# A change to a kernel

A Trainium2 kernel in Tile. Each change is traced through the code before it is run; then its result is given, and at the end why.

## The inputs

The reference program's inputs, by name, type and shape:

~~~text
x: float32 [8, 112, 256]
ctx_512: float32 [8, 375, 128]
L0_attn_Wih_q: float32 [1024, 256]
L0_attn_Whh_q: float32 [1024, 256]
L0_attn_b_q: float32 [1024]
L0_attn_Wih_k: float32 [1024, 256]
L0_attn_Whh_k: float32 [1024, 256]
L0_attn_b_k: float32 [1024]
L0_attn_Wq1: float32 [64, 256]
L0_attn_bq1: float32 [64]
L0_attn_Wq2: float32 [1024, 64]
L0_attn_bq2: float32 [1024]
L0_attn_Wk1: float32 [64, 256]
L0_attn_bk1: float32 [64]
L0_attn_Wk2: float32 [256, 64]
L0_attn_bk2: float32 [256]
L0_attn_Wv: float32 [256, 256]
L0_attn_bv: float32 [256]
L0_attn_Wo: float32 [256, 1024]
L0_xattn_Wq: float32 [256, 256]
L0_xattn_bq: float32 [256]
L0_xattn_Wk: float32 [128, 256]
L0_xattn_bk: float32 [256]
L0_xattn_Wv: float32 [128, 256]
L0_xattn_bv: float32 [256]
L0_ffn_w_gate: int32 [768, 256]
L0_ffn_w_up: int32 [768, 256]
L0_ffn_w_down: int32 [256, 768]
L1_attn_Wq: float32 [256, 256]
L1_attn_bq: float32 [256]
L1_attn_Wk: float32 [256, 256]
L1_attn_bk: float32 [256]
L1_attn_Wv: float32 [256, 256]
L1_attn_bv: float32 [256]
L1_attn_Wo: float32 [256, 256]
L1_attn_bo: float32 [256]
L1_xattn_Wq: float32 [256, 256]
L1_xattn_bq: float32 [256]
L1_xattn_Wk: float32 [128, 256]
L1_xattn_bk: float32 [256]
L1_xattn_Wv: float32 [128, 256]
L1_xattn_bv: float32 [256]
L1_xattn_Wo: float32 [256, 256]
L1_xattn_bo: float32 [256]
L1_ffn_gate_w: float32 [9, 256]
L1_ffn_dyn_gate_w: float32 [8, 128, 256]
L1_ffn_dyn_up_w: float32 [8, 128, 256]
L1_ffn_dyn_down_w: float32 [8, 256, 128]
L1_ffn_sh_gate_w: float32 [1, 512, 256]
L1_ffn_sh_up_w: float32 [1, 512, 256]
L1_ffn_sh_down_w: float32 [1, 256, 512]
L2_attn_Wq: float32 [256, 1024]
L2_attn_Wk: float32 [256, 512]
L2_attn_Wv: float32 [256, 512]
L2_attn_Wo: float32 [1024, 256]
L2_xattn_ln1_g: float32 [256]
L2_xattn_ln1_b: float32 [256]
L2_xattn_ln2_g: float32 [256]
L2_xattn_ln2_b: float32 [256]
L2_xattn_a1_wq: float32 [16, 256, 32]
L2_xattn_a1_wk: float32 [16, 256, 32]
L2_xattn_a1_wv: float32 [16, 256, 32]
L2_xattn_a1_li1_w: float32 [512, 256]
L2_xattn_a1_li1_b: float32 [256]
L2_xattn_a1_lnx_g: float32 [256]
L2_xattn_a1_lnx_b: float32 [256]
L2_xattn_a1_lny_g: float32 [256]
L2_xattn_a1_lny_b: float32 [256]
L2_xattn_a1_ln3_g: float32 [256]
L2_xattn_a1_ln3_b: float32 [256]
L2_xattn_a1_li2_w: float32 [256, 1024]
L2_xattn_a1_li2_b: float32 [1024]
L2_xattn_a1_li3_w: float32 [1024, 256]
L2_xattn_a1_li3_b: float32 [256]
L2_xattn_a2_wq: float32 [16, 256, 32]
L2_xattn_a2_wk: float32 [16, 128, 32]
L2_xattn_a2_wv: float32 [16, 128, 32]
L2_xattn_a2_li1_w: float32 [512, 256]
L2_xattn_a2_li1_b: float32 [256]
L2_xattn_a2_lnx_g: float32 [256]
L2_xattn_a2_lnx_b: float32 [256]
L2_xattn_a2_lny_g: float32 [128]
L2_xattn_a2_lny_b: float32 [128]
L2_xattn_a2_ln3_g: float32 [256]
L2_xattn_a2_ln3_b: float32 [256]
L2_xattn_a2_li2_w: float32 [256, 1024]
L2_xattn_a2_li2_b: float32 [1024]
L2_xattn_a2_li3_w: float32 [1024, 256]
L2_xattn_a2_li3_b: float32 [256]
L2_ffn_w1_w: float32 [1024, 256]
L2_ffn_w1_s: float32 [1024]
L2_ffn_w2_w: float32 [1024, 256]
L2_ffn_w2_s: float32 [1024]
L2_ffn_h1_w: float32 [1024, 1024]
L2_ffn_h1_s: float32 [1024]
L2_ffn_h2_w: float32 [1024, 1024]
L2_ffn_h2_s: float32 [1024]
L2_ffn_w3_w: float32 [256, 1024]
L2_ffn_w3_s: float32 [256]
L3_attn_Wp: float32 [256, 40]
L3_attn_bp: float32 [40]
L3_attn_Wv: float32 [256, 256]
L3_attn_Wo: float32 [256, 256]
L3_xattn_Wq: float32 [256, 256]
L3_xattn_Wkv: float32 [512, 128]
L3_xattn_Wo: float32 [256, 256]
L3_ffn_gate_w: float32 [1024, 256]
L3_ffn_up_w: float32 [1024, 256]
L3_ffn_down_w: float32 [256, 1024]
L3_ffn_s_in: float32 [1]
L3_ffn_s_in_down: float32 [1]
~~~

## The kernel

This version passes the check below. Parts that the changes do not touch are left out, as marked.

~~~python
from contextlib import ExitStack
import numpy as np
import concourse.bass as bass
import concourse.tile as tile
from concourse import bass_isa, mybir
from concourse._compat import with_exitstack
F32 = mybir.dt.float32
I32 = mybir.dt.int32
BF16 = mybir.dt.bfloat16
AF = mybir.ActivationFunctionType
ALU = mybir.AluOpType
AX = mybir.AxisListType
ET = mybir.EngineType
PSUM = bass.MemoryType.PSUM
P = 128
S, NB, D = 112, 8, 256
T = S * NB
HT = T // 2
HB = NB // 2
CTX, CH, NCH, DC = 375, 125, 3, 128
# ... lines 21 to 25 left out
def _fm(w):
    k, n = w.shape
    return w.reshape(k // P, P, n).transpose(1, 0, 2).reshape(P, -1)
def _col(v):
    return v.reshape(-1, P).T
def _row(v):
    return np.broadcast_to(v[None, :], (P, v.shape[0]))
def _spread(w, hd=16, to=32):
    k = w.shape[0]
    out = np.zeros((k, 16, to), w.dtype)
    out[:, :, :hd] = w.reshape(k, 16, hd)
    return out.reshape(k, 16 * to)
_SLOTS = [8 * (n // 2) + 2 * j + n % 2 for n in range(4) for j in range(4)]
def _slots(w):
    return w.reshape(-1, 16, 16)[:, _SLOTS].reshape(w.shape)
def _halves(w):
    out = np.zeros((w.shape[0], 4, 4, 2, 16), w.dtype)
    a = w.reshape(-1, 16, 16)[:, _SLOTS].reshape(-1, 4, 4, 16)
    for n in range(4):
        out[:, n, :, n % 2] = a[:, n]
    return out.reshape(-1, 512)
# ... lines 47 to 53 stand in the diff
    return w.reshape(2, 2, 4, 64, *rest).swapaxes(1, 2).reshape(1024, *rest)
def _down(w):
    return w.transpose(0, 2, 1).reshape(-1, D)
def _weights(inp):
    def g(layer):
        return lambda name: inp[f"{layer}_{name}"]
    a, xa, f = g("L0_attn"), g("L0_xattn"), g("L0_ffn")
    blobs = [
        [("l0a_ih_q", _fm(_gates(a("Wih_q")).T))],
        [("l0a_hh_q", _fm(_gates(a("Whh_q")).T))],
        [("l0a_ih_k", _fm(_gates(a("Wih_k")).T))],
        [("l0a_hh_k", _fm(_gates(a("Whh_k")).T))],
        [("l0a_b_q", _row(_gates(a("b_q")))), ("l0a_b_k", _row(_gates(a("b_k"))))],
        [
            ("l0a_wq2", _pairs(a("Wq2")).T),
            ("l0a_wk2", a("Wk2").T),
            ("l0a_wq1", _fm(a("Wq1").T)),
            ("l0a_wk1", _fm(a("Wk1").T)),
            ("l0a_bv", _row(a("bv"))),
        ],
        [
# ... lines 75 to 92 left out
    gate = np.concatenate([f("dyn_gate_w").reshape(-1, D), f("sh_gate_w").reshape(-1, D)]).T
    up = np.concatenate([f("dyn_up_w").reshape(-1, D), f("sh_up_w").reshape(-1, D)]).T
    down = np.concatenate([_down(f("dyn_down_w")), _down(f("sh_down_w"))])
# ... lines 96 to 115 left out
    for j in range(3):
        cols = slice(512 * j, 512 * j + 512)
        blobs.append([(f"l1f_gate{j}", _fm(gate[:, cols])), (f"l1f_up{j}", _fm(up[:, cols]))])
    for j in range(2):
        blobs.append([(f"l1f_down{j}", _fm(down[768 * j : 768 * j + 768]))])
# ... lines 121 to 127 left out
    def heads(w):
        return w.transpose(1, 0, 2).reshape(w.shape[1], -1)
# ... lines 130 to 160 left out
    for n in ("h1", "h2"):
        for j in range(4):
            blobs.append([(f"l2f_{n}_{j}", _fm(f(f"{n}_w")[256 * j : 256 * j + 256].T))])
    blobs.append([("l2f_w3", _fm(f("w3_w").T))])
    v2 = [(f"l2f_{n}_s", _col(f(f"{n}_s"))) for n in ("w1", "w2", "h1", "h2")]
    for pf in ("a1", "a2"):
        for n in ("lnx_g", "lnx_b", "lny_g", "lny_b", "ln3_g", "ln3_b", "li2_b"):
            v2.append((f"{pf}_{n}", _col(xa(f"{pf}_{n}"))))
# ... lines 169 to 180 left out
            ("l3x_wv", _slots(wkv[:, D:])),
            ("l2f_w3_s", _row(inp["L2_ffn_w3_s"])),
        ],
        [("l3x_wo", _fm(_spread(_slots(xa("Wo"))).T))],
    ]
    raw = [_fm(f("gate_w")), _fm(f("up_w")), _fm(f("down_w"))]
    v3 = [
        ("l3f_s_in", np.broadcast_to(f("s_in")[None, :], (P, 1))),
        ("l3f_s_in_down", np.broadcast_to(f("s_in_down")[None, :], (P, 1))),
    ]
    return blobs, ints, raw, v0 + v1 + v2 + v3
def _constants():
    f32 = np.float32
    i = np.arange(S)
    le = (i[:, None] <= i[None, :]).astype(f32)
    d = i[:, None] - i[None, :]
    k = np.where(np.abs(d) <= 3, np.exp(-(d.astype(f32) ** 2) / f32(2.0 * 0.4**2)), 0).astype(f32)
    local = k / (k.sum(axis=-1, keepdims=True) + f32(1e-10))
    inv = (1.0 / 10000.0 ** (np.arange(0, 128, 2, dtype=f32) / f32(128))).astype(f32)
    ang = np.outer(inv, i.astype(f32)).astype(f32)
# ... lines 201 to 207 stand in the diff
        ("causal", np.where(le.T > 0, f32(0), f32(NEG))),
        ("le", le),
        ("gt", 1 - le),
        ("localT", f32(1.0 - 0.6) * local.T),
        ("cos", np.concatenate([cos, cos])),
        ("sin", np.concatenate([sin, -sin])),
        ("ones", np.ones((S, S), f32)),
        ("pick", pick.reshape(P, 512)),
        ("sums", sums),
        ("first", np.broadcast_to(np.arange(8, 0, -1, dtype=f32)[None], (P, 8))),
    ]
def _lay(parts, cols=None):
    at, where = 0, {}
    width = cols or sum(a.shape[1] for _, a in parts)
    out = np.zeros((P, width), np.float32)
    for name, a in parts:
        assert a.dtype == np.float32, name
        out[: a.shape[0], at : at + a.shape[1]] = a
        where[name] = (at, *a.shape)
        at += a.shape[1]
    assert at <= width
    return out, where, at
def _pack(inp):
    blobs, ints, raw, vec = _weights(inp)
    laid = [_lay(b, COLS) for b in blobs]
    where = {n: (i, *w) for i, (_, ws, _) in enumerate(laid) for n, w in ws.items()}
    v, vw, _ = _lay(vec)
    c, cw, _ = _lay(_constants())
    arrays = {
        "in_x": np.ascontiguousarray(inp["x"]),
        "in_ctx": np.ascontiguousarray(inp["ctx_512"].reshape(NB * CTX, DC)),
        "in_ctxT": np.ascontiguousarray(inp["ctx_512"].reshape(NB * CTX, DC).T),
        "in_w": np.stack([a for a, _, _ in laid]),
        "in_wint": np.stack(ints),
        "in_wq": np.stack(raw),
# ... lines 243 to 245 left out
    return arrays, (where, [n for _, _, n in laid], vw, cw)
class _Ring:
    def __init__(self, nc, pool, src, where, used):
        self.nc, self.pool, self.src, self.where, self.used = nc, pool, src, where, used
        self.tiles, self.dead = [], 0
        self.load()
    def load(self):
        while len(self.tiles) < min(len(self.used), self.dead + NBUF):
# ... lines 254 to 257 left out
            self.tiles.append(t)
# ... lines 259 to 261 left out
    def __call__(self, name, k=None):
        i, at, rows, cols = self.where[name]
        assert self.dead <= i < len(self.tiles), name
        ap = self.tiles[i][:rows, at : at + cols]
        return ap if k is None else ap.rearrange("p (k n) -> p k n", k=k)
class _Kernel:
    def __init__(self, ctx, tc, args, plan):
# ... lines 269 to 271 left out
        pool = ctx.enter_context(tc.tile_pool(name="keep", bufs=1))
        self.small = ctx.enter_context(tc.tile_pool(name="small", bufs=4))
        ring = ctx.enter_context(tc.tile_pool(name="ring", bufs=NBUF))
# ... lines 275 to 278 left out
        nv, ncst = args["in_vec"].shape[1], args["in_const"].shape[1]
# ... lines 280 to 289 left out
    def c(self, name):
        at, rows, cols = self.cw[name]
        return self.cst[:rows, at : at + cols]
    def v(self, name, i=0):
        at, rows, _ = self.vw[name]
        return self.vec[:rows, at + i : at + i + 1]
    def t(self, pool, shape, tag, dt=F32):
        self.n += 1
        return pool.tile(shape, dt, tag=tag, name=f"{tag}_{self.n}")
    def cp(self, out, in_):
# ... lines 300 to 302 left out
        else:
            self.nc.scalar.copy(out, in_)
    def mm(self, out, pairs):
        for i, (lhsT, rhs) in enumerate(pairs):
# ... lines 307 to 333 left out
    def normalise(self, src, dst, rows=S, n=NB, twice=False):
        mv, rs = self.stats(src, rows, n, twice)
        for i in range(n):
            self.nc.vector.tensor_scalar(
                dst[:rows, i, :], src[:rows, i, :], mv[:rows, i, 0:1], rs[:, i : i + 1],
                ALU.subtract, ALU.mult,
            )
    def transposed(self, src, ps, evac, halves=(0, 1), tag="tr"):
        for half in halves:
            for kc in range(2):
                evac(self.turned(src, ps, kc, half, tag), kc, half)
    def ln_T(self, ps, half=None, tag="tr"):
        for h in (0, 1) if half is None else (half,):
            bs = slice(h * HB, (h + 1) * HB)
            self.normalise(self.x[:, bs, :], self.xn[:, bs, :], n=HB)
            for kc in range(2):
                self.cp(self.xnT[:, kc, h * HT : (h + 1) * HT], self.turned(self.xn, ps, kc, h, tag))
    def turned(self, src, ps, kc, half, tag="tr"):
        tp = self.t(ps, [P, 512], tag)
        for j in range(HB):
            self.nc.tensor.transpose(
                tp[:, j * S : (j + 1) * S],
                src[:S, half * HB + j, kc * P : (kc + 1) * P],
# ... lines 357 to 359 left out
    def tokens(self, b, src=None):
        src = self.xnT if src is None else src
        return [src[:, k, b * S : (b + 1) * S] for k in range(src.shape[1])]
    def add_to_x(self, b, ps, row=None):
        nc = self.nc
        if row is not None:
            nc.gpsimd.tensor_tensor(self.x[:S, b, :], self.x[:S, b, :], row[:S, :], ALU.add)
        nc.vector.tensor_tensor(self.x[:S, b, :], ps, self.x[:S, b, :], ALU.add)
    def softmax_rows(self, sc, work, heads, scale, mask=None):
# ... lines 369 to 372 left out
        if mask is not None:
# ... lines 374 to 376 left out
        nc.vector.tensor_tensor(e, src, mx[:, :, None].to_broadcast([S, heads, S]), ALU.subtract)
        nc.scalar.activation(e, e, AF.Exp, scale=scale)
        return e
    def heads_T(self, e, work, ps, heads, mask=None):
# ... lines 381 to 386 left out
        if mask is None:
# ... lines 388 to 391 left out
    def scores(self, ps, qk):
        sc = self.t(ps, [P, 512], "sc")
        for j, (q, k) in enumerate(qk):
            self.mm(sc[:S, j * S : (j + 1) * S], [(q, k)])
        return sc[:S, : len(qk) * S].rearrange("p (h t) -> p h t", h=len(qk))
    def out_T(self, o, work, ps, cols):
        n = cols // P
        oT = self.t(work, [P, n, S], "oT")
        for c0 in range(0, n, 4):
            m = min(4, n - c0)
            tp = self.t(ps, [P, 512], "tr")
            for j in range(m):
                c = c0 + j
                self.nc.tensor.transpose(
                    tp[:, j * S : (j + 1) * S], o[:S, c * P : (c + 1) * P], self.ident[:S, :S]
                )
            self.cp(oT[:, c0 : c0 + m, :], tp[:, : m * S].rearrange("p (c s) -> p c s", c=m))
        return [oT[:, c, :] for c in range(n)]
    def project(self, ps, b, o_T, wo):
        out = self.t(ps, [P, 512], "mm")[:S, :D]
        self.mm(out, [(o, wo[:, c, :]) for c, o in enumerate(o_T)])
        return out
    def self_psum(self, ctx):
        return ctx.enter_context(self.tc.tile_pool(name="ps_self", bufs=2, space=PSUM))
    def l0_attn(self):
        nc, tc, w = self.nc, self.tc, self.w
        with ExitStack() as outer:
            keep = outer.enter_context(tc.tile_pool(name="l0a", bufs=1))
# ... lines 420 to 426 stand in the diff
                wv = w("l0a_wv", 2)
                nc.gpsimd.memset(vv[:S, :, :, 64:65], 1.0)
                bv = w("l0a_bv").rearrange("p (h d) -> p h d", h=4)
                for b in range(NB):
                    pm = self.t(ps, [P, 512], "mm")[:S, :D]
                    self.mm(pm, [(x, wv[:, k, :]) for k, x in enumerate(self.tokens(b))])
                    nc.vector.tensor_tensor(
                        vv[:S, b, :, :64], pm.rearrange("p (h d) -> p h d", h=4), bv[:S], ALU.add
                    )
            self.l0_attend(hs, vv)
        w.done("l0a_bv")
    def ln_T_mm(self, ps, xs):
        self.normalise(self.x, self.xn)
        for half in range(2):
            for kc in range(2):
                tp = self.t(ps, [P, 512], "mm")
                for j in range(HB):
                    self.nc.tensor.transpose(
                        tp[:, j * S : (j + 1) * S],
                        self.xn[:S, half * HB + j, kc * P : (kc + 1) * P],
                        self.ident[:S, :S],
# ... lines 448 to 529 stand in the diff
        with ExitStack() as ctx:
            acts = ctx.enter_context(tc.tile_pool(name="l0a_q", bufs=1))
            work = ctx.enter_context(tc.tile_pool(name="l0a_w", bufs=2))
            ps = self.self_psum(ctx)
            for half in range(2):
                bs = slice(half * HB, (half + 1) * HB)
                hid = []
                for l, name in ((0, "q"), (1, "k")):
                    pm = self.t(ps, [P, 512], "mm")[:64, :HT]
                    w1 = w(f"l0a_w{name}1", 2)
                    self.mm(
                        pm,
                        [(w1[:, k, :], hs[:, :, l, k, bs].rearrange("p t b -> p b t")) for k in range(2)],
                    )
                    h = self.t(acts, [64, HT], f"hid{name}")
                    nc.scalar.activation(h, pm, AF.Relu, bias=self.v(f"l0a_b{name}1"))
                    hid.append(h)
                qT = self.t(acts, [P, 8, HT], "qT")
                kT = self.t(acts, [P, 2, HT], "kT")
                for out, h, n, name, scale in ((qT, hid[0], 8, "q", 0.125), (kT, hid[1], 2, "k", 1.0)):
                    w2 = w(f"l0a_w{name}2")
# ... lines 551 to 556 left out
                for j in range(HB):
                    b = half * HB + j
                    cols = slice(j * S, (j + 1) * S)
                    o = self.t(work, [P, 16, 64], "o")
                    for g in range(4):
                        r = slice((g % 2) * 64, (g % 2) * 64 + 64)
# ... lines 563 to 571 left out
                    oT = self.out_T(o.rearrange("p h d -> p (h d)"), work, ps, 1024)
                    self.add_to_x(b, self.project(ps, b, oT, wo))
    def divided(self, out, av, hd, factor=None):
        nc = self.nc
        n = out.shape[1]
        ri = self.t(self.small, [P, 16], "ri")[:S, :n]
        nc.vector.reciprocal(ri, av[:, :, hd])
        if factor is not None:
# ... lines 580 to 583 left out
    def l0_xattn(self):
        nc, tc, w = self.nc, self.tc, self.w
        with ExitStack() as ctx:
            acts = ctx.enter_context(tc.tile_pool(name="l0x", bufs=1))
            work = ctx.enter_context(tc.tile_pool(name="l0x_w", bufs=2))
            ps = ctx.enter_context(tc.tile_pool(name="ps_l0x", bufs=2, space=PSUM))
# ... lines 590 to 593 left out
            for half in range(2):
                cols = slice(half * HT, (half + 1) * HT)
# ... lines 596 to 599 left out
            for b in range(NB):
                cT = self.ctxT[:, b * CTX : (b + 1) * CTX]
                kT = self.t(work, [P, 2, CTX], "kT")
                for c in range(2):
                    pm = self.t(ps, [P, 512], "mm")[:, :CTX]
                    self.mm(pm, [(wk[:, c * P : (c + 1) * P], cT)])
                    nc.scalar.activation(kT[:, c, :], pm, AF.Identity, bias=self.v("l0x_bk", c))
                vb = self.t(work, [P, NCH, D], "vb")
                for c in range(NCH):
                    pm = self.t(ps, [P, 512], "mm")[:CH, :D]
                    self.mm(pm, [(cT[:, c * CH : (c + 1) * CH], wv)])
                    nc.vector.tensor_tensor(vb[:CH, c, :], pm, bv[:CH, :], ALU.add)
                sc = self.t(ps, [P, 512], "sc")[:S, :CTX]
                self.mm(sc, [(q, kT[:, c, :]) for c, q in enumerate(self.tokens(b, qT))])
# ... lines 614 to 616 left out
                nc.scalar.activation(e, sc, AF.Exp, bias=nm)
# ... lines 618 to 637 left out
    def l0_ffn(self):
        nc, tc = self.nc, self.tc
        with ExitStack() as ctx:
            wp = ctx.enter_context(tc.tile_pool(name="l0f_w", bufs=1))
            acts = ctx.enter_context(tc.tile_pool(name="l0f", bufs=2))
            ps = ctx.enter_context(tc.tile_pool(name="ps_l0f", bufs=2, space=PSUM))
            ws = []
            for i in range(3):
# ... lines 646 to 649 left out
                ws.append(wf)
# ... lines 651 to 653 left out
            for half in range(2):
                hT = self.t(acts, [P, 6, HT], "hT")
                for c in range(6):
                    gu = self.gate_up(ps, wg, wu, slice(c * P, (c + 1) * P), half)
                    sg = self.t(acts, [P, HT], "sg")
                    nc.scalar.activation(sg, gu[:, 0, :HT], AF.Silu)
                    nc.vector.tensor_tensor(hT[:, c, :], gu[:, 1, :HT], sg, ALU.mult)
                self.ffn_out(ps, hT, [wd[:, c, :] for c in range(6)], half)
    def gate_up(self, ps, wg, wu, cols, half):
        gu = self.t(ps, [P, 2, 512], "gu")
        toks = slice(half * HT, (half + 1) * HT)
        for i, m in enumerate((wg, wu)):
            self.mm(gu[:, i, :HT], [(m[:, k, cols], self.xnT[:, k, toks]) for k in range(2)])
        return gu
    def ffn_out(self, ps, hT, wd, half):
        for j in range(HB):
            pm = self.t(ps, [P, 512], "mm")[:S, :D]
            self.mm(pm, [(hT[:, c, j * S : (j + 1) * S], m) for c, m in enumerate(wd)])
            self.add_to_x(half * HB + j, pm)
    def head_scores(self, ps, q, k, hd):
        sc = [self.t(ps, [P, 512], f"s{j}")[:S, : 4 * S].rearrange("p (c t) -> p c t", c=4) for j in range(4)]
        for c in range(4):
            for j in range(4):
                r = slice(32 * j, 32 * j + hd)
                self.mm(sc[j][:, c, :], [(q(r, c), k(r, c))])
        return sc
    def shifts(self, sc, nm, at):
        for j in range(4):
            self.nc.vector.tensor_reduce(nm[:S, :, j, at], sc[j], AX.X, ALU.max, negate=True)
# ... lines 683 to 689 left out
    def weighted(self, ps, eT, vb):
        av = self.t(ps, [P, 512], "av")[:, : 4 * S].rearrange("p (c s) -> p c s", c=4)
        for c in range(4):
            for j in range(4):
                self.nc.tensor.matmul(
                    av[32 * j : 32 * j + 32, c, :], vb[:S, 4 * c + j, :], eT[j][:, c, :],
                    start=True, stop=True, skip_group_check=True,
                )
        return av
    def l1_attn(self):
# ... lines 700 to 702 left out
        with ExitStack() as ctx:
            acts = ctx.enter_context(tc.tile_pool(name="l1a", bufs=1))
            work = ctx.enter_context(tc.tile_pool(name="l1a_w", bufs=2))
            ps1 = ctx.enter_context(tc.tile_pool(name="ps1_l1a", bufs=1, space=PSUM))
            ps = ctx.enter_context(tc.tile_pool(name="ps_l1a", bufs=2, space=PSUM))
# ... lines 708 to 715 left out
            def query_key(half, c, which):
                cols = slice(half * HT, (half + 1) * HT)
# ... lines 718 to 721 left out
            def value(b):
                pm = self.t(ps, [P, 512], "mm")[:S, :D]
                self.mm(pm, [(x, wv[:, k, :]) for k, x in enumerate(self.tokens(b))])
# ... lines 725 to 728 left out
            def score(b):
                cols = slice(b * S, (b + 1) * S)
# ... lines 731 to 736 left out
            def exponent(b):
                cols = slice(b * S, (b + 1) * S)
                qa = qas.pop(b)
                sT = self.head_scores(ps1, lambda r, c: kT[r, c, cols], lambda r, c: qa[r, c, :], 17)
                eTs[b] = []
                for j in range(4):
                    eT = self.t(work, [P, 4, S], f"eT{j}")[:S]
                    nc.scalar.activation(eT, sT[j], AF.Exp)
                    eTs[b].append(eT)
            def attend(b):
                av = self.weighted(ps1, eTs.pop(b), vbs[b % 2])
                oTs[b] = self.t(work, [P, 4, S], "oT")
                nc.scalar.copy(oTs[b], av)
# ... lines 750 to 763 left out
            def divide(b):
                tp = self.chunks_T(ps1, wides.pop(b))
                nc.vector.tensor_tensor(oTs[b], tp, oTs[b], ALU.mult)
                nc.vector.tensor_tensor(oTs[b], lvs.pop(b), oTs[b], ALU.add)
            def result(b):
                oT = oTs.pop(b)
                self.add_to_x(b, self.project(ps, b, [oT[:, c, :] for c in range(4)], wo), bo)
# ... lines 771 to 776 left out
            with tc.manual_schedule(engines={ET.PE, ET.DVE, ET.Activation}):
# ... lines 778 to 796 left out
    def cross(self, name, cT, qsrc, wq, wk, wv, wo, hd, scale, finish, ctx, bq=None, bk=None, bv=None):
        nc, tc = self.nc, self.tc
        acts = ctx.enter_context(tc.tile_pool(name=f"{name}_q", bufs=1))
        work = ctx.enter_context(tc.tile_pool(name=f"{name}_w", bufs=2))
        ps1 = ctx.enter_context(tc.tile_pool(name=f"ps1_{name}", bufs=1, space=PSUM))
        ps = ctx.enter_context(tc.tile_pool(name=f"ps_{name}", bufs=2, space=PSUM))
        ps4 = ctx.enter_context(tc.tile_pool(name=f"ps4_{name}", bufs=4, space=PSUM))
# ... lines 804 to 811 left out
        def key(b, c):
# ... lines 813 to 815 left out
            self.mm(pm, [(wk[:, c * P : (c + 1) * P], cT[:, b * CTX : (b + 1) * CTX])])
            if bk is None:
                nc.scalar.copy(keys[b][:, c, :], pm)
            else:
                nc.scalar.activation(keys[b][:, c, :], pm, AF.Identity, bias=self.v(bk, c))
        def value(b, i):
            pm = self.t(ps1, [P, 512], "mm")[:CH, : 16 * hd]
            at = b * CTX + i * CH
            self.mm(pm, [(cT[:, at : at + CH], wv)])
            src, dst = pm.rearrange("p (h d) -> p h d", h=16), values[b % 2][:CH, i, :, :hd]
            if bv is None:
# ... lines 827 to 830 left out
        def query(half, c):
            cols = slice(half * HT, (half + 1) * HT)
            pm = self.t(ps1, [P, 512], "mm")[:, :HT]
            self.mm(pm, [(wq[:, k, c * P : (c + 1) * P], self.xnT[:, k, cols]) for k in range(2)])
            if bq is None:
# ... lines 836 to 839 left out
        def score(b, c):
            toks = slice(b * S, (b + 1) * S)
            es[b, c] = [self.t(ps4, [P, 512], "sc")[:S, :CTX] for _ in range(4)]
            for j, sc in enumerate(es[b, c]):
                r = slice(32 * j, 32 * j + 32)
                self.mm(sc, [(qT[r, c, toks], keys[b][r, c * nk // 4, :])])
        def exponent(b, c):
            if c == 0 and not dense:
                sums[b] = self.t(self.small, [P, 16], "xsu")[:S]
            for j, sc in enumerate(es[b, c]):
# ... lines 850 to 852 left out
                at = 4 * c + j
                if dense:
                    nc.scalar.activation(e, sc, AF.Exp, bias=nm)
                else:
                    nc.scalar.activation(e, sc, AF.Exp, bias=nm, accum_out=sums[b][:, at : at + 1])
                es[b, c][j] = e
        def turn(b, c, j):
# ... lines 860 to 867 left out
            if j % 2:
                nc.scalar.copy(eT, src)
# ... lines 870 to 872 left out
        def attend(b, c):
            if c == 0:
                avs[b] = self.t(ps1, [P, 512], "av")
            for i in range(NCH):
                for j in range(4):
                    nc.tensor.matmul(
# ... lines 879 to 883 left out
                        skip_group_check=True,
                    )
            if c == 3:
                oTs[b] = self.t(work, [P, 4, S], "xoT")
                nc.scalar.copy(oTs[b], avs.pop(b)[:, : 4 * S].rearrange("p (c s) -> p c s", c=4))
# ... lines 889 to 898 left out
        def divide(b):
# ... lines 900 to 906 left out
            oT = oTs[b]
            nc.vector.tensor_tensor(oT, tp[:, : 4 * S].rearrange("p (c s) -> p c s", c=4), oT, ALU.mult)
# ... lines 909 to 918 left out
        steps = [(b, c) for b in range(NB) for c in range(4)]
        with tc.manual_schedule(engines={ET.PE, ET.DVE, ET.Activation}):
            score(0, 0)
            exponent(0, 0)
            for n, (b, c) in enumerate(steps):
# ... lines 924 to 931 left out
                if n + 1 < len(steps):
                    score(*steps[n + 1])
                turn(b, c, 3)
                if n + 1 < len(steps):
                    exponent(*steps[n + 1])
# ... lines 937 to 962 left out
    def l1_ffn(self):
        nc, tc, w = self.nc, self.tc, self.w
        with ExitStack() as ctx:
            acts = ctx.enter_context(tc.tile_pool(name="l1f", bufs=1))
            work = ctx.enter_context(tc.tile_pool(name="l1f_w", bufs=2))
            ps = ctx.enter_context(tc.tile_pool(name="ps_l1f", bufs=2, space=PSUM))
            self.ln_T(ps)
            route = self.route(ps, acts)
            gw = next(route)
# ... lines 972 to 974 left out
            hTs = [self.t(acts, [P, 12, HT], f"hT{half}") for half in range(2)]
# ... lines 976 to 978 left out
            def weights(half, gw):
                toks = slice(half * HT, (half + 1) * HT)
# ... lines 981 to 985 left out
                nc.scalar.copy(wT[:, toks], tp[:9, :HT])
                for c in range(9):
                    yield
# ... lines 989 to 992 left out
            steps = []
            with tc.manual_schedule(engines={ET.PE, ET.DVE, ET.Activation}):
                for half in range(2):
                    for c in range(12):
                        gu = self.gate_up(ps, gates[c // 4], ups[c // 4], slice((c % 4) * P, (c % 4 + 1) * P), half)
                        sg = self.t(work, [P, HT], "sg")
                        nc.scalar.activation(sg, gu[:, 0, :HT], AF.Silu)
                        if gw is None:
                            gw = next(route)
                        elif not steps:
                            steps = [weights(0, gw), weights(1, gw)]
                        nc.vector.tensor_tensor(hTs[half][:, c, :], gu[:, 1, :HT], sg, ALU.mult)
                        for _ in range(2):
                            if steps:
                                next(steps[0], None)
                for half in range(2):
                    for _ in steps[half]:
                        pass
                    for j in range(HB):
                        pm = self.t(ps, [P, 512], "mm")[:S, :D]
                        self.mm(pm, [(hTs[half][:, c, j * S : (j + 1) * S], m) for c, m in enumerate(down)])
                        if half == 0:
                            for _ in range(4):
                                next(steps[1], None)
                        self.add_to_x(half * HB + j, pm)
        w.done("l1f_down1")
    def route(self, ps, pool):
# ... lines 1020 to 1022 left out
        for b in range(NB):
            self.mm(pl[:, b, :], [(x, rt[:, k, :]) for k, x in enumerate(self.tokens(b))])
# ... lines 1025 to 1032 left out
        yield
# ... lines 1034 to 1038 left out
        tt(pr, dyn, bc(m), ALU.subtract)
        nc.scalar.activation(pr, pr, AF.Exp)
        yield
# ... lines 1042 to 1052 left out
        yield
# ... lines 1054 to 1056 left out
        first = self.c("first")[:S][:, None, :].to_broadcast([S, NB, 8])
        for r in range(4):
# ... lines 1059 to 1061 left out
            tt(sel, sel, first, ALU.mult)
            nc.vector.tensor_reduce(best, sel, AX.X, ALU.max)
            tt(sel, sel, bc(best), ALU.is_equal)
            ex, mu, at = t3("ex"), t2("mu"), t2("at")
            tt(ex, left, bc(top), ALU.subtract)
            nc.scalar.activation(ex, ex, AF.Exp)
            nc.vector.scalar_tensor_tensor(at, top, -1.0, top, ALU.mult, ALU.max)
            tt(fac, ab, bc(at), ALU.max)
            nc.vector.tensor_scalar(fac, fac, TINY, None, ALU.max)
            nc.vector.reciprocal(fac, fac)
            tt(num, bc(top), dyn, ALU.subtract)
            tt(num, num, fac, ALU.mult)
            nc.vector.tensor_scalar(num, num, 0.2, None, ALU.is_le)
            yield
# ... lines 1076 to 1088 left out
            yield
# ... lines 1090 to 1092 left out
        mk, before = t3("mk", 9), t3("before")
# ... lines 1094 to 1097 left out
        yield
        for b in range(1, NB):
            tt(before[:, b, :], before[:, b - 1, :], mk[:, b - 1, 0:8], ALU.add)
        yield
        pc = self.t(ps, [P, 512], "mm")[:S, :64].rearrange("p (b e) -> p b e", b=NB)
        self.mm(pc, [(self.c("le"), md), (self.c("ones"), before)])
        cap = max(int(np.ceil(T / 8 * 1.25)), 4)
# ... lines 1105 to 1111 left out
        tt(ml, ml, bc(m, 9), ALU.subtract)
        nc.scalar.activation(ml, ml, AF.Exp)
        yield
# ... lines 1115 to 1120 left out
        yield ml
    def l2_attn(self):
        nc, tc, w = self.nc, self.tc, self.w
        wq, wk, wv, wo = w("l2a_wq", 2), w("l2a_wk", 2), w("l2a_wv", 2), w("l2a_wo", 8)
        scale = float(1.0 / np.sqrt(np.float32(128)))
        cos, sin = (self.c(n)[:, None, :].to_broadcast([P, HB, S]) for n in ("cos", "sin"))
        with ExitStack() as ctx:
            acts = ctx.enter_context(tc.tile_pool(name="l2a", bufs=1))
# ... lines 1129 to 1131 left out
            for half in range(2):
                toks = slice(half * HT, (half + 1) * HT)
# ... lines 1134 to 1149 left out
                for j in range(HB):
                    b = half * HB + j
                    cols = slice(j * S, (j + 1) * S)
                    vb = self.t(work, [P, 4, P], "vb")
                    pm = self.t(ps, [P, 512], "mm")[:S]
                    self.mm(pm, [(x, wv[:, k, :]) for k, x in enumerate(self.tokens(b))])
                    self.cp(vb[:S], pm.rearrange("p (h d) -> p h d", h=4))
                    o = self.t(work, [P, 8, P], "o")
                    for g in range(2):
                        hs = range(g * 4, g * 4 + 4)
                        sc = self.scores(ps, [(qT[:, h, cols], kT[:, h // 2, cols]) for h in hs])
# ... lines 1161 to 1164 left out
                        for i, h in enumerate(hs):
# ... lines 1166 to 1169 left out
                    oT = self.out_T(o.rearrange("p h d -> p (h d)"), work, ps, 1024)
                    self.add_to_x(b, self.project(ps, b, oT, wo))
# ... lines 1172 to 1177 left out
    def affine_norm(self, src, dst, g, bias, half, twice=False):
        nc = self.nc
        bs = slice(half * HB, (half + 1) * HB)
        self.normalise(src[:, bs, :], dst[:, bs, :], n=HB, twice=twice)
        for b in range(half * HB, (half + 1) * HB):
            on = nc.gpsimd if b % 2 else nc.vector
            on.tensor_tensor(dst[:S, b, :], dst[:S, b, :], g[:S, :], ALU.mult)
            on.tensor_tensor(dst[:S, b, :], dst[:S, b, :], bias[:S, :], ALU.add)
        self.normalise(dst[:, bs, :], self.xn[:, bs, :], n=HB)
    def affine_T(self, out, pf, ln):
        def evac(tp, kc, half):
            self.nc.vector.tensor_scalar(
                out[:, kc, half * HT : (half + 1) * HT], tp,
                self.v(f"{pf}_{ln}_g", kc), self.v(f"{pf}_{ln}_b", kc), ALU.mult, ALU.add,
            )
        return evac
    def l2_xattn(self):
        nc, tc, w = self.nc, self.tc, self.w
        with ExitStack() as outer:
            keep = outer.enter_context(tc.tile_pool(name="l2x", bufs=1))
            x1 = self.t(keep, [P, NB, D], "x1")
            xo = self.t(keep, [P, NB, D], "xo")
            g, bias = w("l2x_ln1_g"), w("l2x_ln1_b")
            self.a1_attend(x1, xo, lambda half: self.affine_norm(self.x, x1, g, bias, half, twice=True))
            yT = self.t(outer.enter_context(tc.tile_pool(name="a2", bufs=1)), [P, NB * CTX], "yT")
            with tc.tile_pool(name="a2_c", bufs=1) as pool:
# ... lines 1204 to 1216 left out
    def attended(self, xo, x1, bias, b, ps):
        nc = self.nc
        nc.gpsimd.tensor_tensor(xo[:S, b, :], x1[:S, b, :], bias[:S, :], ALU.add)
        nc.vector.tensor_tensor(xo[:S, b, :], ps, xo[:S, b, :], ALU.add)
    def a1_attend(self, x1, xo, norm):
# ... lines 1222 to 1225 left out
        with ExitStack() as ctx:
            acts = ctx.enter_context(tc.tile_pool(name="a1", bufs=1))
# ... lines 1228 to 1299 left out
            def result(b):
                oT = oTs.pop(b)
# ... lines 1302 to 1356 left out
    def mha_mlp(self, pf, xo, meanwhile=None):
        nc, tc, w = self.nc, self.tc, self.w
        li2, li3, b3 = w(f"{pf}_li2", 2), w(f"{pf}_li3", 8), w(f"{pf}_li3_b")
        with ExitStack() as ctx:
            acts = ctx.enter_context(tc.tile_pool(name=f"{pf}_m", bufs=2))
            ps = ctx.enter_context(tc.tile_pool(name=f"ps_{pf}m", bufs=2, space=PSUM))
            for half in range(2):
                bs = slice(half * HB, (half + 1) * HB)
                self.normalise(xo[:, bs, :], self.xn[:, bs, :], n=HB)
                self.transposed(self.xn, ps, self.affine_T(self.xnT, pf, "ln3"), (half,))
            for half in range(2):
                toks = slice(half * HT, (half + 1) * HT)
                hT = self.t(acts, [P, 8, HT], "hT")
# ... lines 1370 to 1387 left out
    def l2_ffn(self):
        nc, tc, w = self.nc, self.tc, self.w
        with ExitStack() as ctx:
            acts = ctx.enter_context(tc.tile_pool(name="l2f", bufs=2))
# ... lines 1392 to 1398 left out
            hT = self.t(acts, [P, 8, T], "hT")
            for half in range(2):
                toks = slice(half * HT, (half + 1) * HT)
                for c in range(8):
                    gu = self.gate_up(ps, w1, w2, slice(c * P, (c + 1) * P), half)
                    sg = self.t(work, [P, HT], "sg")
# ... lines 1405 to 1409 left out
            for n in ("h1", "h2"):
                src, hT = hT, self.t(acts, [P, 8, T], "hT")
# ... lines 1412 to 1431 left out
    def l3_attn(self):
# ... lines 1433 to 1436 left out
        with ExitStack() as ctx:
            acts = ctx.enter_context(tc.tile_pool(name="l3a", bufs=1))
# ... lines 1439 to 1455 left out
            def tree(half):
# ... lines 1457 to 1459 left out
                at, n = 0, 2
                for d in range(1, 5):
# ... lines 1462 to 1467 left out
                    at, n = at + n, 2 * n
# ... lines 1469 to 1521 left out
            def result(b):
                oT = oTs.pop(b)
# ... lines 1524 to 1562 left out
    def quantise(self, pool, src, dst, rows, n, gs, amax=None):
# ... lines 1564 to 1596 left out
    def l3_weights(self, pool, ps):
# ... lines 1598 to 1602 left out
        def rounded(i, nk, no):
# ... lines 1604 to 1607 left out
            top, gs = (self.t(pool, [P, 1], n) for n in ("top", "gs"))
# ... lines 1609 to 1614 left out
            flat = wqs[i].rearrange("p o k -> p (o k)")
# ... lines 1616 to 1618 left out
        def turned(i, nk, no):
# ... lines 1620 to 1636 left out
    def l3_ffn(self):
# ... lines 1638 to 1640 left out
        with ExitStack() as ctx:
            acts = ctx.enter_context(tc.tile_pool(name="l3f", bufs=1))
# ... lines 1643 to 1655 left out
            for half in range(2):
                bs = slice(half * HB, (half + 1) * HB)
                flat = [a[:S, bs, :].rearrange("p b d -> p (b d)") for a in (self.xn, xq)]
# ... lines 1659 to 1668 left out
            for b0 in range(0, NB, 2):
                hid = self.t(work, [P, 2, 1024], "hid")[:S]
                for j in range(2):
                    xb = self.tokens(b0 + j, xqT)
                    for i in range(2):
# ... lines 1674 to 1677 left out
                        sg = self.t(work, [P, 512], "sg")[:S]
# ... lines 1679 to 1683 left out
                flat = [a.rearrange("p b d -> p (b d)") for a in (hid, hq)]
                self.quantise(pool, *flat, S, 2048, s_down[:S])
                for j in range(2):
# ... lines 1687 to 1691 left out
                    hT = self.t(work, [P, 8, S], "hqT", BF16)
# ... lines 1693 to 1725 left out
~~~

## The check

Each version is built for the chip and then run in the instruction-level simulator with its race detector on. The run must end, and the outputs must be finite and agree with the reference within bounds. A version can fail by a data race, a semaphore race, a deadlock, NaN or inf, wrong values, a read of memory that it has not written, or a refusal by the build. The simulator fills memory that was never written with NaN and refuses most reads of bytes that still belong to an earlier tile. Tile gives a tile its slot at its first write; tiles of one tag take their slots in the order in which the code first writes them, while other ready work may be reordered; a deadlock over slots is found when the kernel is built. The race detector takes semaphore waits and drains, with what follows from them, as order. Queue order serves between TensorE's matmuls and transposes, except in the row-tile case below; on another engine it does not order a compute instruction's write after an earlier compute instruction's read, whatever the distance. It also counts as data races, when nothing orders them, two engines on one PSUM bank and 32-partition quadrant, reads included; two matmuls from different row tiles of one tiling mode into one bank and quadrant; and two Pool instructions in which different Q7 cores both read or both write the same 16 partitions, the cores being counted from each operand's start partition. A wait on an engine's compute instruction covers its earlier compute instructions. Most reads of SBUF or PSUM bytes last written under another tensor's name are refused, padding included.

## Change 1, to the kernel above

~~~diff
--- before.py
+++ after.py
@@ -47,7 +47,7 @@
 _SHIFT = np.tile(np.arange(32) == 16, 16).astype(np.float32)
 def _gates(w):
     i, f, g, o = np.split(w, 4, axis=0)
-    a = np.stack([i, f, o, g]).reshape(4, 2, 4, 32, *w.shape[1:])
+    a = np.stack([g, i, f, o]).reshape(4, 2, 4, 32, *w.shape[1:])
     return np.moveaxis(a, 2, 0).reshape(1024, *w.shape[1:])
 def _pairs(w):
     rest = w.shape[1:]
@@ -201,7 +201,7 @@
     cos, sin = np.cos(ang), np.sin(ang)
     pick = np.zeros((P, 16, 32), f32)
     for r in range(16):
-        pick[16 * np.arange(8) + r, r, np.arange(8)] = 1
+        pick[8 * r + np.arange(8), r, np.arange(8)] = 1
     sums = (np.arange(P)[:, None] == 32 * np.arange(4)[None, :] + 16).astype(f32)
     return [
         ("ident", np.eye(P, dtype=f32)),
@@ -420,7 +420,7 @@
             hs = self.t(keep, [P, S, 2, 2, NB], "hs")
             vv = self.t(keep, [P, NB, 4, 65], "vv")
             with tc.tile_pool(name="ps_l0a", bufs=2, space=PSUM) as ps:
-                xs = self.t(keep, [P, 2, S // 16, NB, 16], "xs")
+                xs = self.t(keep, [P, 2, S // 16, 16, NB], "xs")
                 self.ln_T_mm(ps, xs)
                 self.lstm(hs, xs, ps)
                 w.done("l0a_b_k")
@@ -448,82 +448,122 @@
                     )
                 bs = slice(half * HB, (half + 1) * HB)
                 self.nc.vector.tensor_copy(
-                    xs[:, kc, :, bs, :].rearrange("p m b r -> p b m r"),
+                    xs[:, kc, :, :, bs].rearrange("p m r b -> p b m r"),
                     tp[:, :HT].rearrange("p (b m r) -> p b m r", b=HB, r=16),
                 )
                 self.nc.scalar.copy(self.xnT[:, kc, half * HT : (half + 1) * HT], tp[:, :HT])
     def lstm(self, hs, xs, ps0):
         nc, tc = self.nc, self.tc
         G = range(4)
+        PARTS = ((0, 128), (128, 64), (192, 64))
         whh = [self.w("l0a_hh_q", 2), self.w("l0a_hh_k", 2)]
         wih = [self.w("l0a_ih_q", 2), self.w("l0a_ih_k", 2)]
         bias = [self.w("l0a_b_q"), self.w("l0a_b_k")]
-        pick = self.c("pick").rearrange("p (r m) -> p r m", r=16)
-        with tc.tile_pool(name="ps_lstm", bufs=2, space=PSUM) as ps, tc.tile_pool(
+        with tc.tile_pool(name="ps_lstm", bufs=1, space=PSUM) as ps, tc.tile_pool(
             name="lstm", bufs=2
         ) as work, tc.tile_pool(name="lstm_c", bufs=1) as cpool:
-            xw = self.t(cpool, [P, 2, S // 16, 1024], "xw")
+            pick = self.c("pick").rearrange("p (r m) -> p r m", r=16)
+            add3 = self.t(cpool, [P, 4, 32], "add3", BF16)
+            for i in range(3):
+                nc.vector.tensor_copy(add3[32 * i : 32 * i + 32], pick[:32, :4, :])
             cell = [self.t(cpool, [P, 64], f"cell{l}") for l in range(2)]
-            def inputs(m, l, half):
-                cols = slice(512 * half, 512 * half + 512)
-                pm = self.t(ps0, [P, 512], "mm")
-                steps = [xs[:, k, m, :, :].rearrange("p b r -> p (b r)") for k in range(2)]
+            first = [self.t(cpool, [P, 1024], f"xw{l}") for l in range(2)]
+            cuts, moved = {}, {}
+            def projected(pm, m, l, cols):
+                steps = [xs[:, k, m, :, :].rearrange("p r b -> p (r b)") for k in range(2)]
                 self.mm(pm, [(x, wih[l][:, k, cols]) for k, x in enumerate(steps)])
-                nc.vector.tensor_tensor(xw[:, l, m, cols], pm, bias[l][:, cols], ALU.add)
-            def from_inputs(t, l):
-                g = self.t(ps, [P, 256], f"g{l}")
+            def inputs(m, l, q):
+                cols = slice(128 * q, 128 * q + 128)
+                pm = self.t(ps0, [P, 512], "mm")[:, :128]
+                for i in range(2):
+                    projected(pm[:, 64 * i : 64 * i + 64], m, l, slice(128 * q + 64 * i, 128 * q + 64 * i + 64))
+                    if i == 0:
+                        yield
+                x = self.t(work, [P, 128], "x")
+                nc.vector.tensor_tensor(x, pm, bias[l][:, cols], ALU.add)
+                if q == 0:
+                    cuts[l] = self.t(cpool, [P, 3, 1024], f"xc{l}", BF16)
+                for i in range(3):
+                    yield
+                    part = cuts[l][:, i, cols]
+                    if i == 2:
+                        nc.gpsimd.tensor_copy(part, x)
+                    else:
+                        nc.scalar.copy(part, x)
+                        nc.gpsimd.tensor_tensor(x, x, part, ALU.subtract)
+                if q == 7:
+                    moved[m, l] = self.t(work, [P, 4, 1024], f"xm{l}", BF16)
+                    for i in range(3):
+                        for r in range(4):
+                            nc.sync.dma_start(
+                                moved[m, l][32 * i : 32 * i + 32, r, :], cuts[l][32 * r : 32 * r + 32, i, :]
+                            )
+            def product(g, lhsT, rhs, l, part, start, stop):
+                at, n = PARTS[part]
                 for j in G:
                     nc.tensor.matmul(
-                        g[32 * j : 32 * j + 32, :],
-                        pick[:, t % 16, :],
-                        xw[:, l, t // 16, 256 * j : 256 * j + 256],
-                        start=True,
-                        stop=t == 0,
-                        skip_group_check=True,
+                        g[32 * j : 32 * j + lhsT.shape[1], :], lhsT, rhs[:, 256 * j + at : 256 * j + at + n],
+                        start=start, stop=stop, skip_group_check=True,
                     )
-                return g
+            def from_inputs(t, l):
+                gs = [self.t(ps, [P, 512], f"g{l}{part}")[:, :n] for part, (_, n) in enumerate(PARTS)]
+                m, r = t // 16, t % 16
+                for part, g in enumerate(gs):
+                    if m == 0:
+                        product(g, pick[:, r, :], first[l], l, part, True, t == 0)
+                    else:
+                        product(g, add3[:96, r % 4, :], moved[m, l][:96, r // 4, :], l, part, True, False)
+                return gs
             for l in range(2):
                 for half in range(2):
-                    inputs(0, l, half)
-            later = [(m, l, half) for m in range(1, S // 16) for l in range(2) for half in range(2)]
-            gs = [from_inputs(0, l) for l in range(2)]
-            hT = [None, None]
-            for t in range(S):
-                for l in range(2):
-                    g = gs[l]
+                    cols = slice(512 * half, 512 * half + 512)
+                    pm = self.t(ps0, [P, 512], "mm")
+                    projected(pm, 0, l, cols)
+                    nc.vector.tensor_tensor(first[l][:, cols], pm, bias[l][:, cols], ALU.add)
+            later = [(m, l, q) for m in range(1, S // 16) for l in range(2) for q in range(8)]
+            running = []
+            hT, turned = [None, None], [None, None]
+            def state(t, l):
+                cT, oT = turned[l]
+                th = self.t(work, [P, 2, NB], f"th{l}")
+                nc.scalar.activation(th, cT[:, :, :NB], AF.Tanh)
+                hT[l] = self.t(work, [P, 2, NB], f"hT{l}")
+                nc.vector.tensor_tensor(hT[l], oT[:, :, :NB], th, ALU.mult)
+                nc.gpsimd.tensor_copy(hs[:, t, l, :, :], hT[l])
+            with tc.manual_schedule(engines={ET.PE, ET.DVE, ET.Activation}):
+                gs = [from_inputs(0, 0), None]
+                for n in range(2 * S):
+                    t, l = n // 2, n % 2
                     if t > 0:
-                        for c in range(2):
-                            for j in G:
-                                nc.tensor.matmul(
-                                    g[32 * j : 32 * j + 32, :],
-                                    hT[l][:, c, :],
-                                    whh[l][:, c, 256 * j : 256 * j + 256],
-                                    start=False,
-                                    stop=c == 1,
-                                    skip_group_check=True,
-                                )
-                    if t + 1 < S:
-                        gs[l] = from_inputs(t + 1, l)
-                    sg = self.t(work, [P, 256], f"sg{l}")
-                    nc.scalar.activation(sg[:, :192], g[:, :192], AF.Sigmoid)
-                    nc.scalar.activation(sg[:, 192:], g[:, 192:], AF.Tanh)
-                    ig, fg, og, gg = (sg[:, 64 * i : 64 * i + 64] for i in range(4))
-                    if t == 0:
-                        nc.vector.tensor_tensor(cell[l], ig, gg, ALU.mult)
-                    else:
+                        for part, g in enumerate(gs[l]):
+                            for c in range(2):
+                                product(g, hT[l][:, c, :], whh[l][:, c, :], l, part, False, c == 1)
+                    ga, gf, go = gs[l]
+                    if n + 1 < 2 * S:
+                        gs[1 - l] = from_inputs((n + 1) // 2, 1 - l)
+                    sg = self.t(work, [P, 4, 64], f"sg{l}")
+                    flat = sg.rearrange("p g u -> p (g u)")
+                    gg, ig, fg, og = (sg[:, i, :] for i in range(4))
+                    nc.scalar.activation(flat[:, :64], ga[:, :64], AF.Tanh)
+                    if n > 0:
+                        state((n - 1) // 2, 1 - l)
+                    nc.scalar.activation(flat[:, 64:128], ga[:, 64:], AF.Sigmoid)
+                    tmp = self.t(work, [P, 64], f"tmp{l}") if t > 0 else cell[l]
+                    nc.vector.tensor_tensor(tmp, ig, gg, ALU.mult)
+                    nc.scalar.activation(flat[:, 128:192], gf, AF.Sigmoid)
+                    nc.scalar.activation(flat[:, 192:], go, AF.Sigmoid)
+                    if t > 0:
                         nc.vector.tensor_tensor(cell[l], cell[l], fg, ALU.mult)
-                        tmp = self.t(work, [P, 64], f"tmp{l}")
-                        nc.vector.tensor_tensor(tmp, ig, gg, ALU.mult)
                         nc.vector.tensor_tensor(cell[l], cell[l], tmp, ALU.add)
-                    th = self.t(work, [P, 64], f"th{l}")
-                    nc.scalar.activation(th, cell[l], AF.Tanh)
-                    h = self.t(work, [P, 64], f"h{l}")
-                    nc.vector.tensor_tensor(h, og, th, ALU.mult)
-                    hT[l] = self.t(work, [P, 2, 32], f"hT{l}")
-                    nc.vector.transpose(hT[l].rearrange("p c b -> p (c b)"), h)
-                    nc.gpsimd.tensor_copy(hs[:, t, l, :, :], hT[l][:, :, :NB])
-                if t % 4 == 2 and later:
-                    inputs(*later.pop(0))
+                    turned[l] = [self.t(work, [P, 2, 32], f"{i}T{l}") for i in "co"]
+                    nc.vector.transpose(turned[l][0].rearrange("p c b -> p (c b)"), cell[l])
+                    nc.vector.transpose(turned[l][1].rearrange("p c b -> p (c b)"), og)
+                    for i in range(2 if n < 16 else 1):
+                        running = [r for r in running if next(r, r) is not r]
+                        if later and (i == 0 if n < 16 else n % 2 == 0):
+                            running.append(inputs(*later.pop(0)))
+                            next(running[-1])
+                state(S - 1, 1)
     def l0_attend(self, hs, vv):
         nc, tc, w = self.nc, self.tc, self.w
         wo = w("l0a_wo", 8)
~~~

### Trace

1. Hunks in order.
- `_gates`: gate order i,f,o,g becomes g,i,f,o.
- `pick`: row index `16*b + r` becomes `8*r + b`.
- `l0_attn`: `xs` becomes `[P, 2, 7, 16, NB]`.
- `ln_T_mm`: the `xs` write follows that layout.
- `lstm`:
  - PSUM pool with `bufs=1` and tags g00..g12.
  - bf16 `add3`, `cuts` (tags xc0, xc1) and `moved` (xm0, xm1); fp32 `first` and `x`.
  - The input projection becomes a generator with SBUF-to-SBUF DMAs.
  - `hT` narrows to 8 columns.
  - `cell` and the o gate are transposed instead of `h`.
  - PE, DVE and ACT are scheduled manually.

2. Gate order. The array is (gate, c, j, 32) and axis 2 moves first, so each j owns 256 columns laid out as gate*64 + c*32 + u. `PARTS` (0,128), (128,64), (192,64) are therefore g|i, f and o. `flat[:, :64]` takes Tanh of `ga[:, :64]`, which is g. Sigmoid covers i, f and o, and the unpacking `gg, ig, fg, og` agrees with this.

3. Layout of x. The `xs` view "p m r b -> p b m r" is [128, 4, 7, 16], as is the `tp` view. "p r b -> p (r b)" gives output row 8r+b, and `pick[8r+b, r, b]` selects exactly that row. For r=15 the rows are 120..127. The (32, b) shape leaves columns 8..31 zero. All 128 rows of `first[l]` are written, over both 512-column halves.

4. `add3`. `pick[:32, :4, :]` holds rows 8r+b for r<4. It is copied to partitions 0, 32 and 64, which start at quadrant boundaries and span 32 partitions each. Rows 96..127 stay unwritten; is any of them read? The only use is `add3[:96, r % 4, :]` against `moved[m, l][:96, ...]`, so no. `moved` rows 0..95 receive all 12 DMAs (3 parts by 4 r), each 32 by 1024, bf16 on both sides, so no cast on the sync queue. `cuts` row 32*rr + 8*(r%4) + b lands at `moved` row 32i + 8*(r%4) + b, slot rr = r//4. The selection agrees.

5. Values. The copy rounds x to bf16, the subtraction leaves the remainder, a second part is taken the same way, and the third part is the rest. Three 8-bit significands cover fp32. `add3` holds ones, and the sum forms in fp32 PSUM. Both operands of that product are bf16; the recurrent product has both in fp32.

6. PSUM space. Six tags at `bufs=1` with [P,512] fp32 take 6 banks. The printed `ps0` users take tag "mm" with `bufs=2`, 2 banks. The total is 8 of 8. Any PSUM pool opened in left-out lines cannot be counted.

7. Written bits. For each part, the first product has `start=True` with 32 output columns, covering every quadrant's 32 partitions. The recurrent product has `lhsT.shape[1]` = 8 and `start=False`, adding to partitions 32j..32j+7. Do the three parts clear each other's bits? Each part has its own bank, and the Trainium skill's PSUM page limits a clear to the output's bank and the quadrants written. Rows 8..31 keep zeros, so their cells are 0 and nothing turns NaN. At t=0 the stop flag falls on the lone product.

8. Two groups in one bank: `inputs` writes `pm[:, 0:64]`, then `pm[:, 64:128]`. The second start clears the bank's bits but not its data, and the first half's accumulation is already complete. DVE reads after both halves.

9. Row tiles. K is 128 or 96, both more than 64 rows from partition 0, so no smaller row tile arises. Column tiles go to distinct quadrants. Each g tile is read only by ACT and `pm` only by DVE. Tile's dependencies separate PE from each reader within a bank, and no bank has two reading engines.

10. One-buffer deadlock? At n=1, `from_inputs(1, 0)` needs g00..g02 free; their readers are the ACT calls of n=0, emitted earlier. At a middle n=100 (l=0), tile g1x is requested; its last readers came at n=99. At n=2S-1=223 no request is made. For the g slots PE thus waits only on earlier ACT work.

11. State order. At n=2 the recurrent product reads `hT[0]`, made at n=1 by `state(0, 0)` from `turned[0]` of n=0. At n=3, `hT[1]` comes from the call at n=2. The final `state(S - 1, 1)` closes t=111, l=1. `hs` is filled for every t and both l.
Transposition puts unit u of quadrant j at partition 32j+u and batch b in column b. Multiplying `oT[:, :, :NB]` by tanh of `cT[:, :, :NB]` equals the former transposed o*tanh(c).

12. Generator timing. A generator takes five `next` calls, the first at its start. There are 96. n=0..15 starts 16, which is all of m=1; the last one (n=15) ends by n=19. `moved[1, 0]` is first needed in `from_inputs(16, 0)` at n=31. m=2 starts at n=16..46, ends by n=50 and is needed at n=63. m=6 ends its starts at n=174, finishes at n=178 and is needed at n=191. No KeyError, and no PE read comes before the DMA in code.

13. `moved` slots, two per l. `moved[3, 0]` is written at n=66 (q=7 starts at n=62). It takes the slot of `moved[1, 0]`, last read by `from_inputs(31, 0)` at n=61. For l=1 the last read is at n=62 and the new write comes at n=82. Both releases are earlier in code, so no cycle.

14. `cuts`, one slot per l. m=2's first ACT write for l=0 comes at n=18. The m=1 DMAs for l=0 are emitted near n=9. q=7 finishes two advances after q=6, so all 1024 columns of three parts are written when the DMAs read. ACT then waits on DMAs that wait on nothing later.

15. `x` and `pm`, two slots each. Starts are two advances apart; `x` lives from advance 1 to advance 4, and the third `x` is allocated at advance 5. `pm` ends at advance 1. Could Pool's in-place subtraction pass ACT's read of `x`? It reads `part`, which that ACT copy produces, so `nc.gpsimd.tensor_tensor(x, x, part, ALU.subtract)` follows it by data.

16. Removed code. `xw` took 57,344 bytes per partition. New: `moved` 32,768, `cuts` 12,288, `first` 8,192, `x` 1,024, `add3` 256, 54,528 in all; the change in the small tiles is slight. `hT` is read by Pool's copy to `hs`, and its reuse two steps later is a Tile dependency. Every Pool operand starts at partition 0, so no two cores share partitions. Pool touches SBUF only.

17. Weighing. No certain fault emerged. The riskiest new access is PE's read of `moved[m, l][:96, ...]` across ACT, Pool and DMA; it is closed by the 12 DMAs emitted at `q == 7` and by the `[:96]` bound. The remaining risks are the full PSUM and builder rules for manual ordering. The forecast is a pass.

Verdict before the run: it passes the check (chance of passing: 82 in 100).

### Result

The version passed the check. It also gave the right result on a Trainium2 chip.

## Why change 1 passed

A near version deadlocked:

~~~text
DeadlockException: Deadlock detected!
Tile w8_14237 (needed by I-14238, InstDMACopy from kernel.py::257) is waiting for a slot of tag 'w' of pool 'ring' (bufs=8); all of that tag's slots are held by w0_70, w1_72, w2_74, w3_76, w4_78, w5_80, w6_82, w7_84.
Tile xm0_429_2695 (needed by I-2696, InstDMACopy from kernel.py::498) is waiting for a slot of tag 'xm0' of pool 'lstm' (bufs=2); all of that tag's slots are held by xm0_207_1290, xm0_99_614.
Tile xm1_591_3717 (needed by I-3718, InstDMACopy from kernel.py::498) is waiting for a slot of tag 'xm1' of pool 'lstm' (bufs=2); all of that tag's slots are held by xm1_153_952, xm1_277_1735.
[cut]
~~~

From that version to this one:

~~~diff
--- before.py
+++ after.py
@@ -559,7 +559,7 @@
                     nc.vector.transpose(turned[l][0].rearrange("p c b -> p (c b)"), cell[l])
                     nc.vector.transpose(turned[l][1].rearrange("p c b -> p (c b)"), og)
-                    for _ in range(2 if n < 16 else 1):
+                    for i in range(2 if n < 16 else 1):
                         running = [r for r in running if next(r, r) is not r]
-                        if later and (n < 16 or n % 2 == 0):
+                        if later and (i == 0 if n < 16 else n % 2 == 0):
                             running.append(inputs(*later.pop(0)))
                             next(running[-1])
~~~

The easiest place to break is the pace of `inputs` against the two slots of tags `xm0` and `xm1`. Here `i == 0 if n < 16` allows one start per step, so n=0..15 starts only m=1. Then m=2 starts at n=16..46 and m=3 at n=48..78. `moved[3, 0]` is first written at n=66; the slot it takes, that of `moved[1, 0]`, was last read by `from_inputs(31, 0)` at n=61. For l=1 the pair is n=82 and n=62. Each release is already behind.

The near version tested `n < 16` inside both passes, so 32 generators started by n=15 (m=1 and m=2), and m=3 followed from n=16. Its `moved[3, 0]` DMAs came at n=34, with both slots held until reads at n=61 or later. The message says so: `xm0_429_2695` waits while `xm0_207_1290` and `xm0_99_614` hold the tag, and `xm1` likewise. The cycle likely closes through `cuts`: m=4's ACT copy at n=50 needs the single `xc0` slot, which those DMAs still read, and the in-order ACT work of `tc.manual_schedule` cannot reach n=61. The `w8` wait is likely a consequence. The deciding rule, that a tile waits until a slot's holder is released, comes from the message.

The trace in hindsight. The forecast was right. Steps 12, 13 and 14 decided it: the recounted starts (96), n=66 against n=61, n=82 against n=62, and ACT's first m=2 copy at n=18 all hold.

Step 9 is false: "no bank has two reading engines". In `ln_T_mm` the `tp` tile, tag "mm", is read by `self.nc.vector.tensor_copy` and by `self.nc.scalar.copy`. Tile serialises two engines on one bank, so nothing broke.

Step 6 left open the PSUM pools in left-out lines; the build settles that space sufficed. The doubt about builder rules for manual ordering is also settled for this version. The chip result was right as well.

To carry over. When a change feeds a manually ordered loop from generators through a tag with few slots, compute for each new tile the step of its first write and the step of the last read of the tile whose slot it takes. Redo it for each start rate, since doubling the starts in an opening phase can put the write ahead of that read.
